# A change to a kernel

A Trainium2 kernel in Tile. Each change is traced through the code before it is run; then its result is given, and at the end why.

## The inputs

From the reference program:

~~~python
kernel_name = 'mk_conv_attn_hybrid_d2_conv_nhwc128_65abf6'
~~~

The reference program's inputs, by name, type and shape:

~~~text
x: float32 [16, 56, 56, 128]
L0_conv_w_qkv: float32 [128, 384]
L0_conv_pos_emb: float32 [13, 13]
L0_conv_w_out: float32 [128, 128]
L0_conv_b_out: float32 [128]
L1_attn_W: float32 [384, 128]
L1_attn_b: float32 [384]
L1_ffn_W: float32 [128, 128]
L1_ffn_V: float32 [128, 128]
L1_ffn_gamma: float32 [128]
L1_ffn_beta: float32 [128]
~~~

## The kernel

This version passes the check below. Parts that the changes do not touch are left out, as marked.

~~~python
import heapq
from contextlib import ExitStack
import concourse.bass as bass
import concourse.tile as tile
from concourse import mybir
from concourse.masks import make_identity
from concourse._compat import with_exitstack
F32 = mybir.dt.float32
AF = mybir.ActivationFunctionType
ALU = mybir.AluOpType
AX = mybir.AxisListType
WS = 7
DISP = 3
NEG = -1e30
HEADS, HD = 4, 32
ROW_PIECES = ((0, 3, 48), (48, 51, 5), (53, 0, 3))
U_ORDER = (7, 0, 1, 2, 3, 4, 5, 6)
KB = 8
WARM = 16
TOL2 = 2.0 ** -38
class Buf:
    def __init__(self, tag):
        self.tag = tag
        self.users = 0
        self.place = None
class Step:
    def __init__(self, engine, cost, rank, emit, after, takes, drops, lag):
        self.engine, self.cost, self.rank, self.emit = engine, cost, rank, emit
        self.takes, self.drops, self.lag = takes, drops, lag
        self.then = []
        self.missing = 0
        for a in after:
            if a is not None:
                a.then.append(self)
                self.missing += 1
class Plan:
    HOP = 0.3
    def __init__(self, bufs):
        self.left = {tag: list(range(n)) for tag, n in bufs.items()}
        self.steps = []
    def step(self, engine, cost, rank, emit, after=(), takes=(), drops=(), lag=None):
        s = Step(engine, cost, rank, emit, after, takes, drops, lag)
        for d in drops:
            d.users += 1
        self.steps.append(s)
        return s
    def emit(self):
        ready = {}
        events = []
        n = 0
        busy = {}
        done = 0
        def push(t, kind, s):
            nonlocal n
            n += 1
            heapq.heappush(events, (t, n, kind, s))
        for s in self.steps:
            ready.setdefault(s.engine, [])
            busy.setdefault(s.engine, False)
            if not s.missing:
                push(0.0, "ready", s)
        order = []
        while events:
            t = events[0][0]
            while events and events[0][0] <= t:
                _, _, kind, s = heapq.heappop(events)
                if kind == "ready":
                    ready[s.engine].append(s)
                elif kind == "idle":
                    busy[s.engine] = False
                else:
                    for d in s.drops:
                        d.users -= 1
                        if not d.users:
                            self.left[d.tag].append(d.place)
                    for a in s.then:
                        a.missing -= 1
                        if not a.missing:
                            ready[a.engine].append(a)
            for e, steps in ready.items():
                if busy[e]:
                    continue
                best = None
                for s in steps:
                    if (best is None or s.rank < best.rank) and all(
                        self.left[d.tag] for d in s.takes
                    ):
                        best = s
                if best is None:
                    continue
                steps.remove(best)
                for d in best.takes:
                    d.place = self.left[d.tag].pop(0)
                busy[e] = True
                order.append(best)
                best.start = t
                done += 1
                push(t + best.cost, "idle", best)
                lag = best.cost if best.lag is None else best.lag
                push(t + lag + self.HOP, "done", best)
        assert done == len(self.steps), (done, len(self.steps))
        self.span = t
        for s in order:
            s.emit()
@with_exitstack
def tile_conv_attn_hybrid(
    ctx: ExitStack,
    tc: tile.TileContext,
    x: bass.AP,
    w_qkv: bass.AP,
    pos_bias: bass.AP,
    w_out: bass.AP,
    b_out: bass.AP,
    attn_wT: bass.AP,
    attn_b: bass.AP,
    ffn_w: bass.AP,
    ffn_wT: bass.AP,
    ffn_vT: bass.AP,
    gamma: bass.AP,
    beta: bass.AP,
    win_mask: bass.AP,
    causal: bass.AP,
    group_avg: bass.AP,
    out: bass.AP,
):
    nc = tc.nc
    B, H, W, C = x.shape
    P = 128
    T = H * W
    CH = 2 * W
    NCH = T // CH
    G = 4
    NG = NCH // G
    NW = W // WS
    WT = WS * WS
    UT = NW * WT
    NU = H // WS
    const = ctx.enter_context(tc.tile_pool(name="const", bufs=1))
    dram = ctx.enter_context(
        tc.tile_pool(name="dram", bufs=1, space=bass.MemoryType.DRAM)
    )
    NJ = CH // KB
    NQ = B // 4
    Q4 = 4 * NCH
    x3_d = dram.tile([B, H, W, C], F32, name="x3_d")
    xs_d = dram.tile([NJ, P, B, KB, NCH], F32, name="xs_d")
    hold = ctx.enter_context(tc.tile_pool(name="hold", bufs=1))
    xt_bufs = [hold.tile([P, NCH, C], F32, name=f"xt_buf{i}") for i in range(3)]
    xw_bufs = [hold.tile([P, NU, NW, 64], F32, name=f"xw_buf{i}") for i in range(2)]
    def load_pieces(b, xt, c0, c1, engines):
        part = x[b].rearrange("(c r) w ch -> r w c ch", r=2)
        i = 0
        for r in range(2):
            for j, col, n in ROW_PIECES:
                engines[i % len(engines)].dma_start(
                    xt[W * r + j : W * r + j + n, c0:c1], part[r, col : col + n, c0:c1]
                )
                i += 1
    def load_xs(to, m, first, last):
        nc.sync.dma_start(
            to.rearrange("p n c -> p (n c)").rearrange("p (b f) -> p b f", b=B)[
                :, first:last
            ],
            xs_d[m, :, first:last].rearrange("p b k n -> p b (k n)"),
        )
    def load_x3(to, m, first, last):
        nc.sync.dma_start(
            to.rearrange("p u w k -> p (u w k)").rearrange("p (g f) -> p g f", g=NQ)[
                :Q4, first:last
            ],
            x3_d.rearrange("b h w c -> (b h w c)").rearrange(
                "(g q f) -> q g f", g=NQ, q=Q4
            )[:, first:last, KB * C * m : KB * C * (m + 1)],
        )
    FIRST = ((0, G), (G, 2 * G), (2 * G, 4 * G), (4 * G, NCH))
    for c0, c1 in FIRST:
        load_pieces(0, xt_bufs[0], c0, c1, (nc.sync, nc.scalar))
    ident = const.tile([P, P], F32, name="ident")
    make_identity(nc, ident)
    wqkv_sb = const.tile([P, 3 * P], F32, name="wqkv_sb")
    nc.sync.dma_start(wqkv_sb, w_qkv)
    gavg_sb = const.tile([P, P], F32, name="gavg_sb")
    nc.scalar.dma_start(gavg_sb, group_avg)
    wout_sb = const.tile([P, P], F32, name="wout_sb")
    nc.scalar.dma_start(wout_sb, w_out)
    bout_sb = const.tile([CH, C], F32, name="bout_sb")
    nc.scalar.dma_start(bout_sb, b_out.partition_broadcast(CH))
    awT_sb = const.tile([P, 3 * P], F32, name="awT_sb")
    nc.scalar.dma_start(awT_sb, attn_wT)
    bv_sb = const.tile([CH, C], F32, name="bv_sb")
    nc.scalar.dma_start(bv_sb, attn_b[2 * C : 3 * C].partition_broadcast(CH))
    fwT_sb = const.tile([P, P], F32, name="fwT_sb")
    nc.scalar.dma_start(fwT_sb, ffn_wT)
    fvT_sb = const.tile([P, P], F32, name="fvT_sb")
    nc.scalar.dma_start(fvT_sb, ffn_vT)
    gamma_sb = const.tile([P, 1], F32, name="gamma_sb")
    nc.scalar.dma_start(gamma_sb, gamma.unsqueeze(1))
    beta_sb = const.tile([P, 1], F32, name="beta_sb")
    nc.scalar.dma_start(beta_sb, beta.unsqueeze(1))
    causal_sb = const.tile([CH, CH], F32, name="causal_sb")
    nc.scalar.dma_start(causal_sb, causal)
    mhalf = const.tile([P, 1], F32, name="mhalf")
    nc.gpsimd.memset(mhalf, -0.5)
    bqk_sb = const.tile([P, 2], F32, name="bqk_sb")
    nc.scalar.dma_start(bqk_sb, attn_b[0 : 2 * C].rearrange("(i p) -> p i", p=P))
    bqk_neg = const.tile([P, 2], F32, name="bqk_neg")
    nc.vector.tensor_scalar(bqk_neg, bqk_sb, -1.0, None, ALU.mult)
    bqk_one = const.tile([P, 2], F32, name="bqk_one")
    nc.vector.tensor_scalar(bqk_one, bqk_sb, 1.0, None, ALU.add)
    mean_sb = const.tile([P, P], F32, name="mean_sb")
    nc.gpsimd.memset(mean_sb, 1.0 / C)
    awc_sb = const.tile([P, 3 * P], F32, name="awc_sb")
    fwTc_sb = const.tile([P, P], F32, name="fwTc_sb")
    with tc.tile_pool(name="ps_c", bufs=2, space=bass.MemoryType.PSUM) as ps_c:
        for w, to, n in ((awT_sb, awc_sb, 3 * P), (fwT_sb, fwTc_sb, P)):
            pc = ps_c.tile([P, n], F32, tag="c", name=f"pcm_{n}")
            nc.tensor.matmul(pc, mean_sb, w, start=True, stop=True)
            nc.vector.tensor_tensor(to, w, pc, ALU.subtract)
            nc.vector.tensor_scalar(to, to, float(C) ** 0.5, None, ALU.mult)
    wmask_sb = const.tile([P, 2, NW, WT], F32, name="wmask_sb")
    nc.sync.dma_start(wmask_sb, win_mask)
    pb_sb = const.tile([P, WT], F32, name="pb_sb")
    nc.gpsimd.memset(pb_sb, 0.0)
    nc.sync.dma_start(pb_sb[0:WT, :], pos_bias)
    nc.sync.dma_start(pb_sb[64 : 64 + WT, :], pos_bias)
    nc.vector.tensor_tensor(
        wmask_sb.rearrange("p a w k -> p (a w) k"),
        wmask_sb.rearrange("p a w k -> p (a w) k"),
        pb_sb.unsqueeze(1).to_broadcast([P, 2 * NW, WT]),
        ALU.add,
    )
    bst = const.tile([P, B * NG, 6], F32, name="bst")
    with ExitStack() as s1:
        keep = s1.enter_context(tc.tile_pool(name="keep", bufs=1))
        big = s1.enter_context(tc.tile_pool(name="big", bufs=1))
        work = s1.enter_context(tc.tile_pool(name="work", bufs=2))
        small = s1.enter_context(tc.tile_pool(name="small", bufs=4))
        psum = bass.MemoryType.PSUM
        ps_a = s1.enter_context(tc.tile_pool(name="ps_a", bufs=1, space=psum))
        ps_b = s1.enter_context(tc.tile_pool(name="ps_b", bufs=3, space=psum))
        ps_st = s1.enter_context(tc.tile_pool(name="ps_st", bufs=1, space=psum))
        BK = 512
        NQ2 = 64 + WT
        pairs = []
        for i in range(2):
            pair = ps_a.tile([P, 2, BK], F32, name=f"pair{i}")
            nc.vector.memset(pair, 0.0)
            pairs.append(pair)
        p_bufs = []
        for i in range(2):
            pb = keep.tile([P, 2, NW, 64], F32, name=f"p_buf{i}")
            nc.gpsimd.memset(pb, 0.0)
            p_bufs.append(pb)
        q_bufs = []
        for i in range(2):
            qb = keep.tile([P, UT], F32, name=f"q_buf{i}")
            q_bufs.append(qb)
        v_bufs = []
        for i in range(2):
            vb = keep.tile([CH, G, C + 1], F32, name=f"v_buf{i}")
            nc.gpsimd.memset(vb, 1.0)
            v_bufs.append(vb)
        for xb in xw_bufs:
            nc.gpsimd.memset(xb, 0.0)
        plan = Plan(
            {
                "a": 2,
                "b": 3,
                "xt": 3,
                "oT": 2,
                "xw": 2,
                "xsT": 2,
                "kT": 2,
                "v": 2,
                "s": 2,
                "pT": 1,
                "xn": 2,
                "xnT": 2,
                "xfT": 1,
                "r": 2,
                "f0": 2,
                "f1": 2,
                "k": 2,
                "A": 2,
            }
        )
        SLOT = 13.0
        def load(b, rank):
            t = {}
            buf = Buf("xt")
            def emit():
                t["xt"] = xt_bufs[buf.place][:CH]
                if b:
                    load_pieces(b, t["xt"], 0, NCH, (nc.sync,))
            s = plan.step("SP", 1.0, rank, emit, takes=[buf], lag=30.0 if b else 2.0)
            if b:
                return t, buf, [s] * NG
            parts = []
            for (c0, c1), lag in zip(FIRST, (4.0, 6.0, 9.0, 12.0), strict=True):
                p = plan.step("SP", 0.1, rank, lambda: None, [s], lag=lag)
                parts += [p] * ((c1 - c0) // G)
            return t, buf, parts
        def transpose_group(pt, xg):
            for cc in range(G):
                nc.tensor.transpose(pt[:, cc, :], xg[:, cc, :], ident[:CH, :CH])
        def turned(b, t, loaded, xw_buf, rank):
            o = {}
            turns, copies = [], []
            R = 2 * G
            stats = []
            o["st"] = None
            for g in range(NG):
                bt = Buf("b")
                rk = rank + SLOT * 6.0 * g / NG
                def turn(g=g):
                    o[g] = ps_b.tile([P, G, CH], F32, tag="b", name=f"ptx_{b}_{g}")
                    transpose_group(o[g], t["xt"][:, G * g : G * (g + 1), :])
                def copy(g=g):
                    xw = o["xw"] = xw_bufs[xw_buf.place]
                    rows = o[g].rearrange("p c (r w j) -> p (c r) w j", r=2, w=NW)
                    y = R * g
                    while y < R * (g + 1):
                        u, i = divmod((y - DISP) % H, WS)
                        n = min(WS - i, R * (g + 1) - y)
                        dst = xw[:, u, :, 0:WT].rearrange("p w (i j) -> p i w j", i=WS)
                        nc.scalar.copy(
                            dst[:, i : i + n], rows[:, y - R * g : y - R * g + n]
                        )
                        y += n
                def stat(g=g):
                    if o["st"] is None:
                        o["st"] = small.tile(
                            [P, NG, 6], F32, tag="gst", name=f"gst_{b}", bufs=2
                        )
                    nc.vector.bn_stats(
                        o["st"][:, g, :], o[g].rearrange("p c t -> p (c t)")
                    )
                pe = plan.step(
                    "PE",
                    0.4,
                    rk,
                    turn,
                    [loaded[g]],
                    takes=[bt] if g else [bt, xw_buf],
                )
                cp = plan.step("ACT", 0.75, rk, copy, [pe], drops=[bt])
                stats.append(plan.step("DVE", 0.63, rk, stat, [pe], drops=[bt]))
                turns.append(pe)
                copies.append(cp)
            rk = rank + SLOT * 6.0
            bg, bv, bb = Buf("b"), Buf("b"), Buf("b")
            def mean():
                o["mv"] = small.tile([P, 2], F32, tag="mv", name=f"mv_{b}", bufs=2)
                nc.vector.bn_aggr(o["mv"], o["st"].rearrange("p g s -> p (g s)"))
            def group_mean():
                o["pg"] = ps_b.tile([P, 1], F32, tag="b", name=f"pgm_{b}")
                nc.tensor.matmul(o["pg"], gavg_sb, o["mv"][:, 0:1], start=True, stop=True)
            def spread():
                o["gm"] = small.tile([P, 1], F32, tag="gm", name=f"gm_{b}", bufs=2)
                nc.vector.tensor_copy(o["gm"], o["pg"])
                d = small.tile([P, 1], F32, tag="gd", name=f"gd_{b}", bufs=2)
                nc.vector.tensor_scalar(d, o["pg"], o["mv"][:, 0:1], None, ALU.subtract)
                o["q"] = small.tile([P, 1], F32, tag="gq", name=f"gq_{b}", bufs=2)
                nc.vector.tensor_scalar(
                    o["q"], d, d, o["mv"][:, 1:2], ALU.mult, ALU.add
                )
            def group_var():
                o["pv"] = ps_b.tile([P, 1], F32, tag="b", name=f"pgv_{b}")
                nc.tensor.matmul(o["pv"], gavg_sb, o["q"], start=True, stop=True)
            def eps():
                o["ve"] = small.tile([P, 1], F32, tag="gve", name=f"gve_{b}", bufs=2)
                nc.vector.tensor_scalar(o["ve"], o["pv"], 1e-5, None, ALU.add)
            def root():
                o["rs"] = small.tile([P, 1], F32, tag="grs", name=f"grs_{b}", bufs=2)
                nc.gpsimd.tensor_tensor(o["rs"], o["ve"], mhalf, ALU.pow)
            def weights():
                o["ws"] = work.tile([P, 3 * P], F32, tag="ws", name=f"ws_{b}")
                nc.scalar.activation(o["ws"], wqkv_sb, AF.Copy, scale=o["rs"])
            def shift():
                o["pb"] = ps_b.tile([P, 3], F32, tag="b", name=f"pgb_{b}")
                for i in range(3):
                    nc.tensor.matmul(
                        o["pb"][:, i : i + 1],
                        o["ws"][:, i * P : (i + 1) * P],
                        o["gm"],
                        start=True,
                        stop=True,
                    )
            def biases():
                bias = small.tile([P, 3], F32, tag="gbias", name=f"gbias_{b}", bufs=2)
                o["bias"] = bias
                nc.vector.tensor_scalar(
                    bias[:, 0:1], o["pb"][:, 0:1], -(HD**-0.5), None, ALU.mult
                )
                nc.vector.tensor_scalar(
                    bias[:, 1:3], o["pb"][:, 1:3], -1.0, None, ALU.mult
                )
            s = plan.step("DVE", 0.4, rk, mean, stats)
            s = plan.step("PE", 0.1, rk, group_mean, [s], takes=[bg])
            s = plan.step("DVE", 0.7, rk, spread, [s], drops=[bg])
            s = plan.step("PE", 0.1, rk, group_var, [s], takes=[bv])
            s = plan.step("DVE", 0.2, rk, eps, [s], drops=[bv])
            s = plan.step("POOL", 0.6, rk, root, [s])
            ws = plan.step("ACT", 0.62, rk, weights, [s])
            s = plan.step("PE", 0.4, rk, shift, [ws], takes=[bb])
            s = plan.step("DVE", 0.35, rk, biases, [s], drops=[bb])
            return o, turns, [*copies, ws, s]
        def row_parts(u):
            y0 = WS * u + DISP
            if y0 + WS <= H:
                return ((0, y0, WS),)
            return ((0, y0, H - y0), (H - y0, 0, WS - (H - y0)))
        last_turn = [None, None]
        last_score = [None, None]
        def window_row(b, u, i, o, t, normed, xw_buf, oT_buf, rank):
# ... lines 416 to 423 left out
            def proj(j, key):
                xk = o["xw"][:, u, :, 0:WT]
                d[key] = ps_b.tile([P, NW, WT], F32, tag="b", name=f"{key}_{n}")
                nc.tensor.matmul(
                    d[key], o["ws"][:, j * P : (j + 1) * P], xk, start=True, stop=True
                )
            def q_out():
                nc.scalar.activation(
                    qT,
                    d["pq"].rearrange("p w k -> p (w k)"),
                    AF.Identity,
                    bias=o["bias"][:, 0:1],
                    scale=HD**-0.5,
                )
            def k_out():
                d["kT"] = work.tile([P, UT], F32, tag="kT", name=f"kT_{n}")
                nc.scalar.activation(
                    d["kT"],
                    d["pk"].rearrange("p w k -> p (w k)"),
                    AF.Identity,
                    bias=o["bias"][:, 1:2],
                )
            def values():
                d["pv"] = ps_b.tile([P, NW // 2, P], F32, tag="b", name=f"pv_{n}")
                for w2 in range(NW // 2):
                    nc.tensor.matmul(
                        d["pv"][:, w2, :],
                        o["xw"][:, u, 2 * w2 : 2 * w2 + 2, :].rearrange(
                            "p w k -> p (w k)"
                        ),
                        o["ws"][:, 2 * P : 3 * P],
                        start=True,
                        stop=True,
                    )
            def v_out():
                d["v"] = work.tile([P, NW // 2, P], F32, tag="v", name=f"v_{n}")
                nc.scalar.copy(d["v"], d["pv"])
            def scores():
                sc = pairs[asc.place]
                d["sc"] = sc
                for w in range(NW):
                    for hh in range(2):
                        for hp in range(2):
                            r = HD * (2 * hp + hh)
                            nc.tensor.matmul(
                                sc[64 * hh : 64 * hh + WT, hp, w * WT : (w + 1) * WT],
                                qT[r : r + HD, w * WT : (w + 1) * WT],
# ... lines 471 to 474 left out
            def masked():
                d["s"] = work.tile([P, 2, NW, WT], F32, tag="s", name=f"s_{n}")
                mask = wmask_sb[:, 1 if u == NU - 1 else 0]
                nc.vector.tensor_tensor(
                    d["s"].rearrange("p h w k -> p h (w k)"),
                    d["sc"][:, :, 0:UT],
                    mask.rearrange("p w k -> p (w k)")
                    .unsqueeze(1)
                    .to_broadcast([P, 2, UT]),
                    ALU.add,
                )
                d["sf"] = d["s"].rearrange("p h w k -> p (h w) k")
            def maxima():
                d["mx"] = small.tile([P, nb], F32, tag="mx", name=f"mx_{n}")
                nc.vector.tensor_reduce(d["mx"], d["sf"], AX.X, ALU.max)
            def minus():
                nc.gpsimd.tensor_tensor(
                    d["sf"],
                    d["sf"],
                    d["mx"].unsqueeze(2).to_broadcast([P, nb, WT]),
                    ALU.subtract,
                )
            prf = pr.rearrange("p h w k -> p (h w) k")[:, :, 0:WT]
            def expo():
                nc.scalar.activation(prf, d["sf"], AF.Exp)
            def sums():
                d["sm"] = small.tile([P, nb], F32, tag="sm", name=f"sm_{n}")
                nc.vector.tensor_reduce(d["sm"], prf, AX.X, ALU.add)
                d["rc"] = small.tile([P, nb], F32, tag="rc", name=f"rc_{n}")
                nc.vector.reciprocal(d["rc"], d["sm"])
            def scaled():
                nc.gpsimd.tensor_tensor(
                    prf, prf, d["rc"].unsqueeze(2).to_broadcast([P, nb, WT]), ALU.mult
                )
            def turn():
                pt = pairs[apt.place].rearrange("p h (w q) -> p h w q", w=NW // 2)
                d["pt"] = pt
                for hp in range(2):
                    for w2 in range(NW // 2):
                        nc.tensor.transpose(
                            pt[:, hp, w2, 0:NQ2],
                            pr[0:NQ2, hp, 2 * w2 : 2 * w2 + 2, :].rearrange(
                                "p w k -> p (w k)"
                            ),
                            ident[0:NQ2, 0:NQ2],
                        )
            def turn_out():
                d["pT"] = work.tile([P, 2, NW // 2, P], F32, tag="pT", name=f"pT_{n}", bufs=1)
                nc.scalar.copy(d["pT"][..., 0:NQ2], d["pt"][..., 0:NQ2])
            def mix():
                pa = pairs[apa.place]
                d["pa"] = pa
                for w2 in range(NW // 2):
                    for h in range(HEADS):
                        for par in range(2):
                            a = 64 * par
                            nc.tensor.matmul(
                                pa[HD * h : HD * (h + 1), par, w2 * WT : (w2 + 1) * WT],
                                d["v"][a : a + WT, w2, HD * h : HD * (h + 1)],
# ... lines 534 to 539 left out
            def mix_out():
                if "oT" not in t:
                    t["oT"] = big.tile([P, H, W], F32, tag="oT", name=f"oT_{b}", bufs=2)
                rows = t["oT"].rearrange("p y (w q j) -> p q w y j", w=NW // 2, q=2)
                for par in range(2):
                    src = d["pa"][:, par, 0 : UT // 2].rearrange(
                        "p (w i j) -> p w i j", w=NW // 2, i=WS
                    )
                    for i0, y0, m in row_parts(u):
                        nc.scalar.activation(
                            rows[:, par, :, y0 : y0 + m],
                            src[:, :, i0 : i0 + m],
                            AF.Identity,
                            bias=o["bias"][:, 2:3],
                        )
            st = plan.step
            pq = st("PE", 0.7, rank, lambda: proj(0, "pq"), [*normed, last_score[i % 2]], takes=[bq])
            q = st("ACT", 0.6, rank, q_out, [pq], drops=[bq])
# ... lines 558 to 577 left out
        def layer_scale(t, g, d, key, rank, after):
            n = f"{key}{t['b']}_{g}"
            def stats():
                st6 = small.tile([CH, G, 6], F32, tag="lst", name=f"lst_{n}")
                d["st"] = st6
                for cc in range(G):
                    nc.vector.bn_stats(st6[:, cc, :], t["xt"][:, G * g + cc, :])
            def join():
                s6 = d["st"].rearrange("p c s -> p s c")
                dm = small.tile([CH, G], F32, tag="ld", name=f"ld_{n}")
                v = small.tile([CH, G], F32, tag="lv", name=f"lv_{n}")
# ... lines 589 to 593 left out
                d["rs"] = small.tile([CH, G], F32, tag="lrs", name=f"lrs_{n}")
# ... lines 595 to 597 left out
            def scale():
                d["xn"] = work.tile([CH, G, C], F32, tag="xn", name=f"xn_{n}")
                nc.gpsimd.tensor_tensor(
                    d["xn"],
                    t["xt"][:, G * g : G * (g + 1), :],
                    d["rs"].unsqueeze(2).to_broadcast([CH, G, C]),
                    ALU.mult,
                )
            def turn():
                d["pt"] = ps_b.tile([P, G, CH], F32, tag="b", name=f"pt_{n}")
                transpose_group(d["pt"], d["xn"])
            xn, bt = Buf("xn"), Buf("b")
            s = plan.step("DVE", 1.14, rank, stats, after)
            s = plan.step("POOL", 2.2, rank, join, [s])
            sc = plan.step("POOL", 1.04, rank, scale, [s], takes=[xn])
            s = plan.step("PE", 0.4, rank, turn, [sc], takes=[bt], drops=[xn])
            return s, bt, sc
        def token_group(b, g, i, t, turned_x, rows_done, oT_buf, rank):
            n = f"{b}_{g}"
            d, df = {}, {}
            st = plan.step
            v1 = v_bufs[i % 2]
            sl = slice(G * g, G * (g + 1))
            def plus_bias():
                nc.gpsimd.tensor_tensor(
                    t["xt"][:, sl, :],
                    t["xt"][:, sl, :],
                    bout_sb.unsqueeze(1).to_broadcast([CH, G, C]),
                    ALU.add,
                )
            def project():
                d["po"] = ps_b.tile([CH, G, C], F32, tag="b", name=f"po_{n}")
                oTf = t["oT"].rearrange("p y w -> p (y w)")
                for cc in range(G):
                    c = G * g + cc
                    nc.tensor.matmul(
                        d["po"][:, cc, :],
                        oTf[:, c * CH : (c + 1) * CH],
                        wout_sb,
                        start=True,
                        stop=True,
                    )
            def plus_attention():
                nc.vector.tensor_tensor(
                    t["xt"][:, sl, :], d["po"], t["xt"][:, sl, :], ALU.add
                )
# ... lines 644 to 656 left out
            def x_out():
                d["xnT"] = work.tile([P, G, CH], F32, tag="xnT", name=f"xnT_{n}")
                nc.scalar.copy(d["xnT"], d["pt"])
            xnT = Buf("xnT")
            xo = st("ACT", 0.55, rank, x_out, [s], takes=[xnT], drops=[bt])
            def feature(j):
                key = f"f{j}"
                bp, r, f = Buf("b"), Buf("r"), Buf(key)
                def proj():
                    d[f"p{j}"] = ps_b.tile([P, G * CH], F32, tag="b", name=f"pqk{j}_{n}")
                    nc.tensor.matmul(
                        d[f"p{j}"],
                        awc_sb[:, j * P : (j + 1) * P],
                        d["xnT"].rearrange("p c t -> p (c t)"),
                        start=True,
                        stop=True,
                    )
                def relu():
                    d[f"r{j}"] = work.tile([P, G * CH], F32, tag="r", name=f"r{j}_{n}")
                    nc.scalar.activation(
                        d[f"r{j}"],
                        d[f"p{j}"],
                        AF.Relu,
                        bias=bqk_neg[:, j : j + 1],
                        scale=-1.0,
                    )
                def expo():
                    nc.scalar.activation(d[f"r{j}"], d[f"r{j}"], AF.Exp, scale=-1.0)
                def larger():
                    d[key] = work.tile([P, G, CH], F32, tag=key, name=f"{key}_{n}")
                    nc.vector.scalar_tensor_tensor(
                        d[key].rearrange("p c t -> p (c t)"),
                        d[f"p{j}"],
                        bqk_one[:, j : j + 1],
                        d[f"r{j}"],
                        ALU.add,
                        ALU.max,
                    )
# ... lines 695 to 700 left out
            def values():
                d["pv"] = ps_b.tile([CH, G, C], F32, tag="b", name=f"plv_{n}")
                for cc in range(G):
                    nc.tensor.matmul(
                        d["pv"][:, cc, :],
                        d["xnT"][:, cc, :],
                        awc_sb[:, 2 * P : 3 * P],
                        start=True,
                        stop=True,
                    )
            def v_out():
                nc.vector.tensor_tensor(
                    v1[:, :, 0:C],
                    d["pv"],
                    bv_sb.unsqueeze(1).to_broadcast([CH, G, C]),
                    ALU.add,
                )
# ... lines 718 to 720 left out
            def turn_k():
                d["pk"] = ps_b.tile([CH, G, C], F32, tag="b", name=f"ptk_{n}")
                for cc in range(G):
                    nc.tensor.transpose(d["pk"][:, cc, :], d["f1"][:, cc, :], ident)
            def k_out():
                d["k"] = work.tile([CH, G, C], F32, tag="k", name=f"k_{n}")
                nc.scalar.copy(d["k"], d["pk"])
# ... lines 728 to 730 left out
            def products():
                d["pA"] = ps_b.tile([CH, G, CH], F32, tag="b", name=f"pA_{n}")
                for cc in range(G):
                    nc.tensor.matmul(
                        d["pA"][:, cc, :],
                        d["f1"][:, cc, :],
                        d["f0"][:, cc, :],
                        start=True,
                        stop=True,
                    )
            def A_out():
                d["A"] = work.tile([CH, G, CH], F32, tag="A", name=f"A_{n}")
                nc.vector.tensor_tensor(
                    d["A"],
                    d["pA"],
                    causal_sb.unsqueeze(1).to_broadcast([CH, G, CH]),
                    ALU.mult,
                )
# ... lines 749 to 751 left out
            def attend(cc):
                c = G * g + cc
                if cc == 0:
                    d["pn"] = pairs[apn.place][:CH]
                to = d["pn"][:, cc // 2, (C + 1) * (cc % 2) : (C + 1) * (cc % 2 + 1)]
                if c > 0:
                    nc.tensor.matmul(
                        to, d["f0"][:, cc, :], t["state"], start=True, stop=False
                    )
                nc.tensor.matmul(
                    to, d["A"][:, cc, :], v1[:, cc, :], start=c == 0, stop=True
                )
            def gather(cc):
                c = G * g + cc
                if c == 0:
                    t["pd"] = ps_st.tile([P, C + 1], F32, tag="st", name=f"pd_{b}")
                nc.tensor.matmul(
                    t["pd"],
                    d["k"][:, cc, :],
                    v1[:, cc, :],
                    start=c == 0,
                    stop=True,
                    skip_group_check=True,
                )
            def copy_state(cc):
                t["state"] = work.tile(
                    [P, C + 1], F32, tag="state", name=f"state_{b}_{G * g + cc}", bufs=2
                )
                nc.scalar.copy(t["state"], t["pd"])
            pns = []
            s = None
            for cc in range(G):
                takes = [apn] if cc == 0 else []
                drops = [bfq, A]
                pn = st(
                    "PE",
                    0.45,
                    rank,
                    lambda cc=cc: attend(cc),
                    [Ao, vo, chain["state"], s],
                    takes=takes,
                    drops=drops,
                )
                s = pn
                pns.append(pn)
                if G * g + cc == NCH - 1:
                    chain["state"] = None
                    continue
                gt = st(
                    "PE",
                    0.22,
                    rank,
                    lambda cc=cc: gather(cc),
                    [ko, vo, chain["kept"], pn],
                    drops=[k],
                )
                s = gt
                chain["state"] = chain["kept"] = st(
                    "ACT", 0.27, rank, lambda cc=cc: copy_state(cc), [gt]
                )
            last_pd[i % 2] = s
            def divisors():
                pn4 = d["pn"][:, :, 0 : 2 * (C + 1)].rearrange(
                    "p a (i c) -> p a i c", i=2
                )
                d["pn4"] = pn4
                den = small.tile([CH, 2, 2], F32, tag="den", name=f"den_{n}")
                nc.vector.tensor_scalar(den, pn4[:, :, :, C], 1e-6, None, ALU.add)
                d["rd"] = small.tile([CH, 2, 2], F32, tag="rd", name=f"rd_{n}")
                nc.vector.reciprocal(d["rd"], den)
            def update():
                for cc in range(G):
                    c = G * g + cc
                    nc.vector.scalar_tensor_tensor(
                        t["xt"][:, c, :],
                        d["pn4"][:, cc // 2, cc % 2, 0:C],
                        d["rd"][:, cc // 2, cc % 2 : cc % 2 + 1],
                        t["xt"][:, c, :],
                        ALU.mult,
                        ALU.add,
                    )
            s = st("DVE", 0.36, rank, divisors, pns)
            up = st("DVE", 1.4, rank, update, [s, scaled], drops=[apn])
            s, bt, scaled = layer_scale(t, g, df, "f", rank, [up])
            def xf_out():
                d["xfT"] = work.tile([P, G, CH], F32, tag="xfT", name=f"xfT_{n}", bufs=1)
                nc.scalar.copy(d["xfT"], df["pt"])
            def whole():
                d["pw"] = ps_b.tile([P, G, CH], F32, tag="b", name=f"pw_{n}")
                nc.tensor.matmul(d["pw"], fwTc_sb, d["xfT"], start=True, stop=True)
            def batch_stats():
                nc.vector.bn_stats(
                    bst[:, b * NG + g, :], d["pw"].rearrange("p c t -> p (c t)")
                )
            def xs_out():
                if "xsT" not in t:
                    t["xsT"] = big.tile([P, CH, NCH], F32, tag="xsT", name=f"xsT_{b}", bufs=2)
                nc.scalar.copy(
                    t["xsT"][:, :, sl], d["pw"].rearrange("p c j -> p j c")
                )
            bw, xfT = Buf("b"), Buf("xfT")
            takes = [t["xs_buf"]] if g == 0 else []
            s = st("ACT", 0.55, rank, xf_out, [s], takes=[xfT], drops=[bt])
            s = st("PE", 0.78, rank, whole, [s], takes=[bw], drops=[xfT])
            xs = st(
                "ACT", 0.55, rank, xs_out, [s], takes=takes, drops=[bw, t["xs_buf"]]
            )
            st("DVE", 0.63, rank, batch_stats, [s], drops=[bw])
            return up, xs, scaled
        def store(b, t, xt_buf, done, rank):
            def emit():
                part = x3_d[b].rearrange("(c r) w ch -> r w c ch", r=2)
                for r in range(2):
                    for j, col, n in ROW_PIECES:
                        nc.sync.dma_start(
                            part[r, col : col + n], t["xt"][W * r + j : W * r + j + n]
                        )
            return plan.step("SP", 1.0, rank, emit, done, drops=[xt_buf], lag=20.0)
        def store_inputs(b, t, done, rank):
            def emit():
                for r in range(2):
                    for m in range(W // KB):
                        t0 = KB * m - DISP
                        cuts = (
                            ((0, W + t0, -t0), (-t0, 0, KB + t0))
                            if t0 < 0
                            else ((0, t0, KB),)
                        )
                        for k0, p0, n in cuts:
                            nc.sync.dma_start(
                                xs_d[r * (W // KB) + m, :, b, k0 : k0 + n, :],
                                t["xsT"][:, W * r + p0 : W * r + p0 + n, :],
                            )
            return plan.step(
                "SP", 1.0, rank, emit, done, drops=[t["xs_buf"]], lag=20.0
            )
        stored = []
        for b in range(B):
            base = SLOT * NU * b
            t, xt_buf, loaded = load(b, base - 2 * SLOT * NU)
            t["b"] = b
            t["xs_buf"] = Buf("xsT")
            oT_buf, xw_buf = Buf("oT"), Buf("xw")
            o, turns, normed = turned(b, t, loaded, xw_buf, base - SLOT * 7.0)
            rows = {}
            for s, u in enumerate(U_ORDER):
                rows[u] = window_row(
                    b, u, b * NU + s, o, t, normed, xw_buf, oT_buf, base + SLOT * s
                )
            ups, xss, scs = [], [], []
            for g in range(NG):
                need = {(y - DISP) % H // WS for y in range(2 * G * g, 2 * G * (g + 1))}
                up, xs, sc = token_group(
                    b,
                    g,
                    b * NG + g,
                    t,
                    turns[g],
                    [rows[u] for u in need],
                    oT_buf,
                    base + SLOT * (2.6 + NU * g / NG),
                )
                ups.append(up)
                xss.append(xs)
                scs.append(sc)
            end = base + SLOT * (NU + 4)
            s3 = store(b, t, xt_buf, [*ups, *scs], end)
            stored.append((s3, store_inputs(b, t, xss, end)))
        ahead = {"xs": {}, "x3": {}}
        def fetch(kind, m, buf, first, last, after, takes=()):
            def emit():
                if kind == "xs":
                    ahead[kind][m] = xt_bufs[buf.place]
                    load_xs(ahead[kind][m], m, first, last)
                else:
                    ahead[kind][m] = xw_bufs[buf.place]
                    load_x3(ahead[kind][m], m, first, last)
            return plan.step("SP", 1.0, end, emit, after, takes=takes, lag=20.0)
        def x3_until(b):
            return [s for s, _ in stored[:b]]
        def xs_until(b):
            return [s for _, s in stored[:b]]
        f12, f13, f3a, f3b = Buf("xt"), Buf("xt"), Buf("xw"), Buf("xw")
        M1, M2 = NJ - 2, NJ - 1
        a = fetch("xs", M1, f12, 0, B - 2, xs_until(B - 2), [f12])
        a3 = fetch("x3", 0, f3a, 0, NQ - 1, [a, *x3_until(B - 4)], [f3a])
        a = fetch("xs", M1, f12, B - 2, B - 1, [a, *xs_until(B - 1)])
        a = fetch("xs", M2, f13, 0, B - 1, [a], [f13])
        b3 = fetch("x3", 1, f3b, 0, NQ - 1, [a3, *x3_until(B - 4)], [f3b])
        a = fetch("xs", M1, f12, B - 1, B, [a, b3, *xs_until(B)])
        a = fetch("xs", M2, f13, B - 1, B, [a])
        with tc.manual_schedule():
            plan.emit()
        early = const.tile([P, 1], F32, name="early")
        nc.scalar.activation(early, mhalf, AF.Sigmoid)
        bmv = const.tile([P, 2], F32, name="bmv")
        nc.vector.bn_aggr(bmv, bst.rearrange("p g s -> p (g s)"))
        bsc = const.tile([P, 1], F32, name="bsc")
        nc.vector.tensor_scalar(bsc, bmv[:, 1:2], 1e-5, None, ALU.add)
        nc.gpsimd.tensor_tensor(bsc, bsc, mhalf, ALU.pow)
        nc.vector.tensor_tensor(bsc, bsc, gamma_sb, ALU.mult)
        bsh = const.tile([P, 1], F32, name="bsh")
        nc.vector.tensor_tensor(bsh, bmv[:, 0:1], bsc, ALU.mult)
        nc.vector.tensor_tensor(bsh, beta_sb, bsh, ALU.subtract)
    SEG = NCH
    GB = B // 2
    out_q = (
        out.rearrange("b h w c -> (b h w c)")
        .rearrange("(g q j c) -> q g j c", g=NQ, q=Q4, j=CH)
    )
    with ExitStack() as s2:
        rin = s2.enter_context(tc.tile_pool(name="rin", bufs=1))
        ryo = s2.enter_context(tc.tile_pool(name="ryo", bufs=2))
        rst = s2.enter_context(tc.tile_pool(name="rst", bufs=1))
        psum = bass.MemoryType.PSUM
        ps_s = s2.enter_context(tc.tile_pool(name="ps_s", bufs=1, space=psum))
        ps_o = s2.enter_context(tc.tile_pool(name="ps_o", bufs=2, space=psum))
        y0 = rst.tile([P, B, SEG], F32, name="y0")
        yend = rst.tile([P, B, SEG], F32, name="yend")
        nc.gpsimd.memset(y0, 0.0)
        z_bufs = []
        for i in range(6):
            zb = ps_s.tile([P, 2, GB, SEG], F32, name=f"z_buf{i}")
            nc.tensor.matmul(
                zb.rearrange("p k b s -> p (k b s)"),
                ident,
# ... lines 978 to 983 left out
        xs_ring = [rin.tile([P, NCH, C], F32, name=f"xs_ring{i}") for i in range(2)]
# ... lines 985 to 988 left out
        x3_ring.append(rin.tile([P, NU, NW, 64], F32, name="x3_ring"))
        def xs_of(m):
            to = ahead["xs"].get(m, xs_ring[m % 3])
            return to.rearrange("p n c -> p (n c)").rearrange(
                "p (b k n) -> p b k n", b=B, k=KB
            )
        def x3_of(m):
            return (
                x3_ring[m % 3]
                .rearrange("p u w k -> p (u w k)")
                .rearrange("p (g k c) -> p g k c", g=NQ, k=KB)[:Q4]
            )
        def inputs(pair):
            m, k, ns, slot, _ = pair
            for g in range(2):
                nc.vector.tensor_scalar(
                    z_bufs[3 * g + slot][:, :, :, 0:ns],
                    xs_of(m)[:, GB * g : GB * (g + 1), k : k + 2, 0:ns].rearrange(
                        "p b k s -> p k b s"
                    ),
                    bsc,
                    None,
                    ALU.mult,
                )
        def step(z, y_prev, y):
            if y_prev is not None:
                nc.tensor.matmul(
                    z, fvT_sb, y_prev, start=False, stop=True, skip_group_check=True
                )
            nc.scalar.activation(y, z, AF.Sigmoid, bias=bsh)
        def segments(n, prev):
            warm = prev is None
            pairs = []
            if warm:
                prev = [None, None]
                for j in range(CH - WARM, CH, 2):
                    pairs.append((j // KB, j % KB, SEG - 1, len(pairs) % 3, True))
            for j in range(0, CH, 2):
                pairs.append((j // KB, j % KB, SEG, len(pairs) % 3, False))
            def load_inputs(m):
                if m not in ahead["xs"]:
                    load_xs(xs_ring[m % 3], m, 0, B)
            def load_layer(m):
                first = NQ - 1 if n == "a" and m in ahead["x3"] else 0
                load_x3(x3_ring[m % 3], m, first, NQ)
            blocks = {}
            def turned_half(at, h):
                m, k = at
                y, _ = blocks[m]
                if h == 0:
                    blocks["po"] = ps_o.tile([Q4, NQ, C], F32, tag="o", name=f"pot_{n}{m}_{k}")
                for q in range(NQ // 2 * h, NQ // 2 * (h + 1)):
                    nc.tensor.transpose(
                        blocks["po"][:, q, :],
                        y[:, k, 4 * q : 4 * (q + 1), :].rearrange("p b s -> p (b s)"),
                        ident,
                    )
            def plus_layer(at):
                m, k = at
                y, o = blocks[m]
                nc.vector.tensor_tensor(
                    o[:, :, k, :], blocks["po"], x3_of(m)[:, :, k, :], ALU.add
                )
                if k == KB - 1:
                    nc.sync.dma_start(out_q[:, :, KB * m : KB * (m + 1), :], o)
                    if m + 3 < NJ:
                        load_layer(m + 3)
# ... lines 1056 to 1059 left out
            inputs(pairs[1])
            last = None
            for p, (m, k0, ns, slot, warming) in enumerate(pairs):
                if not warming and k0 == 0:
                    y = ryo.tile([P, KB, B, SEG], F32, tag="y", name=f"y_{n}_{m}")
                    o = ryo.tile([Q4, NQ, KB, C], F32, tag="o", name=f"o_{n}_{m}")
                    blocks[m] = y, o
                for i in range(2):
                    k = k0 + i
                    for g in range(2):
                        gb = slice(GB * g, GB * (g + 1))
                        if not warming:
                            to = blocks[m][0][:, k, gb, :]
                        elif KB * m + k == CH - 1:
                            to = y0[:, gb, 1:SEG]
                        else:
                            yw = ryo.tile(
# ... lines 1077 to 1079 left out
                        z = z_bufs[3 * g + slot][:, i, :, 0:ns]
                        if not warming and KB * m + k == 0:
                            prev[g] = y0[:, gb, :]
                        step(z, prev[g], to)
                        prev[g] = to
                        if last is not None:
                            turned_half(last, g)
                    if last is not None:
                        plus_layer(last)
                    if not warming:
                        last = m, k
                    if i == 0 and p + 2 < len(pairs):
                        inputs(pairs[p + 2])
                        m2, k2, _, _, warming2 = pairs[p + 2]
                        if not warming2 and k2 == KB - 2 and m2 + 3 < NJ:
                            load_inputs(m2 + 3)
            nc.vector.tensor_copy(yend, blocks[NJ - 1][0][:, KB - 1])
            turned_half(last, 0)
            turned_half(last, 1)
            plus_layer(last)
        with tc.manual_schedule():
            segments("a", None)
        d = rst.tile([P, B, SEG - 1], F32, name="seam")
# ... lines 1103 to 1107 left out
        cnt = rst.tile([P, 1], F32, name="seam_count")
        nc.vector.tensor_reduce(cnt, d, AX.XY, ALU.add)
        ones = rst.tile([P, 1], F32, name="ones")
        nc.vector.memset(ones, 1.0)
        pc = ps_o.tile([1, 1], F32, tag="o", name="pc")
        nc.tensor.matmul(pc, cnt, ones, start=True, stop=True)
        bad = rst.tile([1, 1], mybir.dt.int32, name="bad")
        nc.vector.tensor_scalar(
# ... lines 1116 to 1123 left out
def _constants():
# ... lines 1125 to 1139 left out
    causal = (time[:, None] <= time[None, :]).astype(np.float32)
    ch = np.arange(128) // 4
    avg = (ch[:, None] == ch[None, :]).astype(np.float32) * np.float32(0.25)
    return {"win_mask": mask, "causal": causal, "group_avg": avg}
def _arrays(inputs):
# ... lines 1145 to 1164 left out
def _program(arrays):
    import concourse.bacc as bacc
    nc = bacc.Bacc("TRN2", target_bir_lowering=False, num_devices=1)
    args = [
        nc.dram_tensor(n, a.shape, mybir.dt.from_np(a.dtype), kind="ExternalInput").ap()
        for n, a in arrays.items()
    ]
    shape = arrays["in_x_dram"].shape
    args.append(nc.dram_tensor("out_0_dram", shape, F32, kind="ExternalOutput").ap())
    with tile.TileContext(nc) as tc:
        tile_conv_attn_hybrid(tc, *args)
    return nc
def kernel(**inputs):
    from concourse.bass_utils import run_bass_kernel_spmd as run
    arrays = _arrays(inputs)
    r = run(_program(arrays), [arrays], core_ids=[0])
    return r.results[0]["out_0_dram"]
~~~

## The check

Each version is built for the chip and then run in the instruction-level simulator with its race detector on. The run must end, and the outputs must be finite and agree with the reference within bounds. A version can fail by a data race, a semaphore race, a deadlock, NaN or inf, wrong values, a read of memory that it has not written, or a refusal by the build. The simulator fills memory that was never written with NaN and refuses most reads of bytes that still belong to an earlier tile. Tile gives a tile its slot at its first write; tiles of one tag take their slots in the order in which the code first writes them, while other ready work may be reordered; a deadlock over slots is found when the kernel is built.

## Change 1, to the kernel above

~~~diff
--- before.py
+++ after.py
@@ -142,7 +142,8 @@
     NJ = CH // KB
     NQ = B // 4
     Q4 = 4 * NCH
-    x3_d = dram.tile([B, H, W, C], F32, name="x3_d")
+    PADQ = P - Q4
+    x3_d = dram.tile([B * T + PADQ * CH, C], F32, name="x3_d")
     xs_d = dram.tile([NJ, P, B, KB, NCH], F32, name="xs_d")
     hold = ctx.enter_context(tc.tile_pool(name="hold", bufs=1))
     xt_bufs = [hold.tile([P, NCH, C], F32, name=f"xt_buf{i}") for i in range(3)]
@@ -164,13 +165,16 @@
             xs_d[m, :, first:last].rearrange("p b k n -> p b (k n)"),
         )
     def load_x3(to, m, first, last):
+        src = x3_d.rearrange("(q j) c -> q (j c)", j=CH)[
+            :, KB * C * m : KB * C * (m + 1)
+        ]
+        at = src[Q4 * first : Q4 * (last - 1) + P]
+        step = [[at.ap[0][0], P], [Q4 * at.ap[0][0], last - first], at.ap[1]]
         nc.sync.dma_start(
             to.rearrange("p u w k -> p (u w k)").rearrange("p (g f) -> p g f", g=NQ)[
-                :Q4, first:last
+                :, first:last
             ],
-            x3_d.rearrange("b h w c -> (b h w c)").rearrange(
-                "(g q f) -> q g f", g=NQ, q=Q4
-            )[:, first:last, KB * C * m : KB * C * (m + 1)],
+            bass.AP(tensor=at.tensor, offset=at.offset, ap=step),
         )
     FIRST = ((0, G), (G, 2 * G), (2 * G, 4 * G), (4 * G, NCH))
     for c0, c1 in FIRST:
@@ -860,7 +864,9 @@
             return up, xs, scaled
         def store(b, t, xt_buf, done, rank):
             def emit():
-                part = x3_d[b].rearrange("(c r) w ch -> r w c ch", r=2)
+                part = x3_d[T * b : T * (b + 1)].rearrange(
+                    "(c r w) ch -> r w c ch", r=2, w=W
+                )
                 for r in range(2):
                     for j, col, n in ROW_PIECES:
                         nc.sync.dma_start(
~~~

### Trace

1. The diff in order.
 - Hunk 1: `x3_d` changes from `[B, H, W, C]` to `[B * T + PADQ * CH, C]`, with `PADQ = P - Q4`.
 - Hunk 2: `load_x3` now reads through a hand-built `bass.AP` with dims [128 rows][last - first][KB * C]. Its destination grows from `[:Q4, first:last]` to `[:, first:last]`.
 - Hunk 3: `store` takes `x3_d[T * b : T * (b + 1)]` and splits `(c r w) ch`.
 - PSUM banks, pool tags and Plan steps are untouched.

2. Numbers. ROW_PIECES covers W = 56, so CH = 112. With H = 56, T = 3136, NCH = 28, Q4 = 112 and PADQ = 16. `load_xs` views 28*128 = 3584 floats as B pieces of KB*NCH = 224, so B = 16 and NQ = 4. The new DRAM tile has 50176 + 1792 = 51968 rows of 128 floats. Viewed as `(q j) c -> q (j c)` with j = 112, that is 464 rows of 14336 floats: 448 real rows and 16 pad rows.

3. Does `store` put the same bytes where they were? Image b begins at row 3136*b. With r = 2 and w = 56, c is 3136/112 = 28. Element (r, w, c) is token 112c + 56r + w, which matches the old order `(c r) w`. For b = 0 the rows are 0..3135, for b = 7 they are 21952..25087, and for b = 15 they are 47040..50175. Each piece `part[r, col : col + n]` is [n, 28, 128], equal to the SBUF side `t["xt"][W * r + j : W * r + j + n]`. The three pieces cover columns 48..52, 53..55 and 0..47, so all 56 are written. Real tokens are complete and unmoved. The last row written by any store is 50175.

4. Does the load give partitions 0..111 the old data? `src` has row step 14336 and inner [1, 1024] at offset 1024m. `at` starts at row 112*first. The pattern is [[14336, 128], [112*14336, n], [1, 1024]]. Partition p, group g reads row 112*(first + g) + p, which is the former `(g q f) -> q g f` indexing for p < 112. At m = 0 the columns are 0..1023, at m = 6 they are 6144..7167, and at m = 13 they are 13312..14335. The values agree.

5. Is the pattern in bounds and legal? For first = 0, last = 3, `at` covers rows 0..351 and the highest row read is 224 + 127 = 351. For first = 3, last = 4, it covers rows 336..463 and the highest is 463. For first = 0, last = 4, the highest is 336 + 127 = 463. All lie inside 464 rows. Overlapping source rows only repeat a source, which the Trainium skill's DMA page allows ("A source may repeat"). The partition-only-in-dim-0 rule concerns the SBUF side, and there dim 0 is the 128 partitions. Both sides hold 128 x n x 1024 elements with a contiguous last dim and a common dtype.

6. Does the destination have room? `xw_bufs` and `x3_ring` are [P, NU, NW, 64], that is 4096 floats per partition. The view is [128, 4, 1024], and `first:last` stays within four groups. Partitions 112..127 already belong to these tiles, so no other tile is overwritten and SBUF does not grow.

7. What do partitions 112..127 receive in the early fetches? `fetch("x3", 0, f3a, 0, NQ - 1, ...)` has groups 0, 1, 2. The extra rows are 112..127, 224..239 and 336..351. The last set is image 12, chunks 0..15. The stated dependence is `x3_until(B - 4)`, images 0..11 only, so might image 12 be unwritten here? The fetch also follows `a`, which follows `xs_until(B - 2)`, so store_inputs of images 12 and 13 are done in the plan. Image 12's x3 store needs `ups` and `scs`. Each `xs` step is downstream of its group's `sc`, and image 12's store has a lower rank than the fetch's `end`. So it becomes ready no later than its store_inputs and wins the equal-rank choice on SP. Its emission precedes the fetch, and so it does for `b3`, which follows `a3`.

8. Is that store's completion ordered with the fetch? Both are traced accesses to the one DRAM tile `x3_d`, and the hand-built AP keeps `at.tensor`. Tile's access history on that tensor yields the wait. The printed lines show nothing that detaches the AP from it, so this closes on `tensor=at.tensor`, though it relies on tracking by tensor. The groups read hold written data.

9. Who writes the rows read by the remaining loads? `load_layer` sets `first = NQ - 1 if n == "a" and m in ahead["x3"] else 0` and calls `load_x3(x3_ring[m % 3], m, first, NQ)`. So `last` is 4 on every such call. Group 3 on partitions 112..127 reads q rows 336 + 112 = 448 up to 463, columns 1024m..1024m + 1023. Those are DRAM rows 50176..51967.

10. Is anything written there? The only writes to `x3_d` are in `store`, and step 3 ends them at row 50175. No memset or DMA fills `PADQ * CH` rows, and `dram.tile` only allocates. The pad is never written. `load_layer(m + 3)` is printed in `plus_layer`, called at k = KB - 1 while m + 3 < 14, so m = 3..13 all make this read on every schedule. The initial calls sit in left-out lines, but the finding does not need them.

11. Does a consumer use the bad partitions? `x3_of` ends in `[:Q4]`, and `plus_layer` adds only `x3_of(m)[:, :, k, :]` into `o`, which has Q4 partitions. The output therefore never takes the NaN fill. What remains is the DMA's own source read: 16 x 1024 floats of never-written DRAM per load. The check names a read of unwritten memory as a failure in itself, whether or not the value is used afterwards.

12. Weighing. Layout, bounds, shapes and ordering come out right, and the output values would be right. The certain fault is the pad read, 16 rows past the last image in each load reaching group 3. No schedule avoids it. The forecast is a refused read of never-written DRAM in the second phase. The remaining doubt is whether a plain DMA from NaN-filled DRAM into unused partitions is refused; if it is not, the version would pass.

Verdict before the run: it reads memory that it has not written, or goes out of bounds (chance of passing: 32 in 100).

### Result

The version produced NaN or inf.

~~~text
NonfiniteError: x3_d_60 has 16384 nan elements, 12.5%
~~~

## Trying a fix

Steps 9 and 10 found it. The 16384 nan elements are 16 pad rows of 1024 floats; 12.5% of a load makes it 128 x 1024, one group, so `first = NQ - 1`. The `PADQ * CH` rows of `x3_d` need finite data before any load.

~~~diff
--- before.py
+++ after.py
@@ -234,4 +234,8 @@
         ALU.add,
     )
+    nc.sync.dma_start(
+        x3_d[B * T : B * T + PADQ * CH],
+        x[0].rearrange("h w c -> (h w) c")[0 : PADQ * CH],
+    )
     bst = const.tile([P, B * NG, 6], F32, name="bst")
     with ExitStack() as s1:
~~~

The copy fills rows 50176 to 51967 from the first 1792 of the 3136 tokens of `x[0]`, so every pad row is written and finite, and `[:Q4]` keeps those values out of the output. It takes no SBUF or PSUM. Risks are the DRAM-to-DRAM form, one more write to order before the hand-built overlapping reads, and a race on image 12 that the first message hid. They look smaller than the certain gain. Chance of passing: 85 in 100.

The patched version passed the check.

The pass confirms that filling the pad ends the message and that no race on image 12 lay behind it; the patched version was not run on a chip. The patch cures the fault: every row that `load_x3` reads is now written. It keeps the 128-partition loads and adds one DRAM-to-DRAM copy before `plan`. That the failing load has `first = NQ - 1` rests on the printed `load_layer`; its callers for m = 0 and 1 are left out.

## Why change 1 failed

The deciding rule is the check's: memory that was never written holds NaN, and NaN in what a DMA reads fails the version even where nothing uses it. The stated fill and the message give it. Before the change, the source view had `q=Q4` rows per group over an `x3_d` without pad rows, which kept every read on the real rows.

By the code, a chip would only move leftover bytes of the same allocation into partitions 112..127 that nothing uses; not run.

The trace in hindsight. The forecast reached the right cause but named a different symptom: the "refused read of never-written DRAM" of step 12 came as a count of NaN elements in `x3_d`.

Steps 9 and 10 decided it: group 3 reads q rows 448..463 and no store goes past row 50175. Step 10 leaned on m = 3..13. Those pad reads are real, but a four-group load would show 3.125%, so the message belongs to a single-group load, m = 0 or 1, whose calls are in left-out lines; step 9 had quoted its `first`.

Step 3 misreads `ROW_PIECES`: 48..52, 53..55 and 0..47 are the SBUF offsets j, while the columns are 51..55, 0..2 and 3..50. All 56 are still covered, so its conclusion stands.

Step 8's ordering rested on how Tile tracks a hand-built AP, a guess. The patched version keeps the same AP and passed with the race detector on, which fits the guess without proving how the tracking works. The doubt in step 12 is settled: NaN headed for unused partitions still fails the check.

To carry over. When a load is widened to 128 partitions by padding its DRAM source, check who writes the pad rows before the first load: this checker reports NaN in what a DMA reads, even if later slices drop those partitions.
